# A change to a kernel

A Trainium2 kernel in raw Bass. Each change is traced through the code before it is run; then its result is given, and at the end why.

## The inputs

From the reference program:

~~~python
kernel_name = 'mk_audio_tower_d2_tok_audfeat1024_r4_0099a7'
~~~

The reference program's inputs, by name, type and shape:

~~~text
x: float32 [64, 256, 256]
L0_tok_conv_w: float32 [256, 256, 16]
L0_tok_conv_b: float32 [256]
L0_tok_proj_w: float32 [256, 768]
L0_tok_proj_b: float32 [256]
L0_tok_ln_g: float32 [256]
L0_tok_ln_b: float32 [256]
L0_tok_pos_table: float32 [4096, 256]
L0_attn_time_decay: float32 [256]
L0_attn_time_first: float32 [256]
L0_attn_time_mix_k: float32 [256]
L0_attn_time_mix_v: float32 [256]
L0_attn_time_mix_r: float32 [256]
L0_attn_Wk: float32 [256, 256]
L0_attn_Wv: float32 [256, 256]
L0_attn_Wr: float32 [256, 256]
L0_attn_Wo: float32 [256, 256]
L0_ffn_gate_w: float32 [256, 8]
L0_ffn_gate_b: float32 [8]
L0_ffn_expert_w: float32 [8, 256, 256]
L0_ffn_expert_b: float32 [8, 256]
L1_attn_w_ih_0: float32 [1024, 256]
L1_attn_w_hh_0: float32 [1024, 256]
L1_attn_b_0: float32 [1024]
L1_attn_w_ih_1: float32 [1024, 256]
L1_attn_w_hh_1: float32 [1024, 256]
L1_attn_b_1: float32 [1024]
L1_attn_proj_w: float32 [256, 256]
L1_attn_proj_b: float32 [256]
L1_attn_ln_g: float32 [256]
L1_attn_ln_b: float32 [256]
L1_ffn_w_gate: float32 [704, 256]
L1_ffn_w_up: float32 [704, 256]
L1_ffn_w_down: float32 [256, 704]
~~~

## The kernel

This version passes the check below. Parts that the changes do not touch are left out, as marked.

~~~python
from contextlib import ExitStack
import concourse.bass as bass
from concourse import mybir
F32 = mybir.dt.float32
I32 = mybir.dt.int32
ALU = mybir.AluOpType
ACT = mybir.ActivationFunctionType
AX_X = mybir.AxisListType.X
P = 128
SEQ, T, D = 64, 16, 256
BS = 16
ROWS = SEQ * T
TILES = ROWS // P
DC = D // P
CH = 4
CR = ROWS // CH
CT = CR // P
KQ = 4
G = 2
GR = ROWS // G
GT = GR // P
GS = SEQ // G
TP = T + 1
E = 8
INNER = 704
HALF = INNER // 2
IC = (INNER + P - 1) // P
GB = -(-2 * INNER // 512)
GU = 2 * INNER // P
WP = T - 2
BLK = 16
WN = -(-(GU * D + DC * INNER) // (WP * BLK)) * BLK
EPS = 1e-5
RSQRT_SEED = float(0x5F3759DF)
STICKY = 1.0 - 2.0 ** -23
MAGIC = 2.0 ** 22
def program(nc, a, out):
    with ExitStack() as ctx:
        def sb(name, shape, dt=F32):
            return ctx.enter_context(nc.sbuf_tensor(name, shape, dt))
        def sem(name):
            return ctx.enter_context(nc.semaphore(name))
# ... lines 43 to 70 left out
        lprojw = sb("lprojw", [P, DC, D])
        gatew = sb("gatew", [P, DC, E])
        expb = sb("expb", [E, D])
        wd_t = arena[:, 30848:32384].rearrange("p (c d) -> p c d", c=IC)
        ewm = arena[:, 26016:27104].rearrange("p (c r) -> p c r", c=DC)
        h = sb("h", [P, TILES, D])
        xn = sb("xn", [P, TILES, D])
        ident = sb("ident", [P, P])
        rows = sb("rows", [P, 6, D])
        pos = sb("pos", [P, D])
        gateb = sb("gateb", [P, E])
        cols = sb("cols", [P, 6, DC])
        ewu = sb("ewu", [P, 2, DC])
        lbias = arena[:, 12448:13472].rearrange("p (l m) -> p l m", l=2)
        bst = sb("bst", [P, TILES, 6])
        mv = sb("mv", [P, TILES, 2])
        rs = sb("rs", [P, 4, TILES])
        lg = sb("lg", [P, 3, GT, E])
        lgs = sb("lgs", [P, 3, GT])
        wT = sb("wT", [E, GR])
        ones8 = sb("ones8", [P, 1])
        hT = [sb("h0T", [P, 2, DC, SEQ]), sb("h1T", [P, 2, DC, SEQ])]
        hrow = sb("hrow", [P, 2, P])
        xstep = sb("xstep", [P, 2, DC, SEQ])
        cst = sb("cst", [P, 2, DC * SEQ])
        ff = arena[:, 21920:25440].rearrange("p (a i) -> p a i", a=5)
        ff_steps, ff_silu = ff[:, 3], ff[:, 4]
        ff_scale = arena[:, 25440:25440 + 3 * 2 * INNER // BLK]
        gat = ff[:, 0:2, 0:512]
        act = ff[:, 2:4, 0:512]
        ltmp = arena[:, 24736:25760].rearrange("p (l a b) -> p l a b", l=2, a=4)
        bsc = arena[:, 32384:32768].rearrange("p (a b) -> p a b", a=2)
        ps = ctx.enter_context(nc.psum_tensor("ps", [P, 8, 512], F32))
        yt = comb[:, :, :, :].rearrange("p a b c -> p (a b c)")[:, 0:2048].rearrange("p (c s t) -> p c s t", c=DC, s=SEQ)
        hqt = comb[:, :, :, :].rearrange("p a b c -> p (a b c)")[:, 2048:2048 + IC * P].rearrange("p (c r) -> p c r", c=IC)
        bscf = bsc[:, :, :].rearrange("p a b -> p (a b)")
# ... lines 107 to 109 left out
        xflat = xtp[:, :, :, :].rearrange("p c s t -> p (c s t)")
        wf_tmp, wf_x = xflat[:, 0:WN], xflat[:, WN:2 * WN]
        xtp4 = xflat[:, 0:2048].rearrange("p (j d) -> p j d", j=TILES)
# ... lines 113 to 179 left out
        xq_diff = sem("xq_diff")
# ... lines 181 to 186 left out
        wqt_ready = sem("wqt_ready")
        state_zero = sem("state_zero")
        l_sum = [sem("l0_sum"), sem("l1_sum")]
        l_pre = [sem("l0_pre"), sem("l1_pre")]
        l_act = [sem("l0_act"), sem("l1_act")]
        l_cell = [sem("l0_cell"), sem("l1_cell")]
        cell_part = [sem("l0_cell_part"), sem("l1_cell_part")]
        l_tanh = [sem("l0_tanh"), sem("l1_tanh")]
        l_h = [sem("l0_h"), sem("l1_h")]
        y_copied = sem("y_copied")
        lp_ready = sem("lp_ready")
        lp_bias = sem("lp_bias")
        gelu_ready = sem("gelu_ready")
        xq0_ready = sem("xq0_ready")
        xq_ready = sem("xq_ready")
        xqt_turned = sem("xqt_turned")
        xqt_ready = sem("xqt_ready")
        gu_ready = sem("gu_ready")
        silu_ready = sem("silu_ready")
        gu_used = sem("gu_used")
        hq_ready = sem("hq_ready")
# ... lines 208 to 211 left out
        dve_chain = sem("dve_chain")
        pool_chain = sem("pool_chain")
        act_chain = sem("act_chain")
        def ff_scales(j):
            n = INNER // BLK
            s = (j % 3) * 2 * n
            return ff_scale[:, s:s + n], ff_scale[:, s + n:s + 2 * n]
        def loads(c, q):
            return c // 2 + 1 - (c % 2 == 0 and q == 0)
        def bc(ap, shape):
            return ap.to_broadcast(shape)
        block = ctx.enter_context(nc.Block())
        @block.sync
        def _(sp):
            def load_convw(q):
                sp.dma_start(convw[:, q * 4:q * 4 + 4], a["convw"][:, q * 4:q * 4 + 4]).then_inc(convw_in[q], 16)
# ... lines 228 to 259 left out
            for s in range(2):
                sp.wait_ge(out_done[s], 8 * TILES)
        @block.gpsimd
        def _(pool):
            count = [0]
            def link(ins):
                count[0] += 1
                ins.then_inc(pool_chain, 1)
                pool.wait_ge(pool_chain, count[0])
            link(pool.memset(ident[:], 0.0))
            pool.affine_select(out=ident[:], in_=ident[:], compare_op=ALU.not_equal, fill=1.0, base=0,
                               pattern=[[-1, P]], channel_multiplier=1).then_inc(ident_made, 1)
            pool.memset(xtp[:, :, :, 0:1], 0.0).then_inc(pads_made, 1)
            pool.memset(hT[0][:], 0.0).then_inc(hT_ready[0], 1)
            pool.memset(hT[1][:, 1], 0.0).then_inc(hT_ready[1], 1)
            pool.memset(hT[1][:, 0], 0.0).then_inc(y_copied, 1)
            pool.memset(cst[:], 0.0).then_inc(state_zero, 1)
            def deviations(c):
                pool.wait_ge(mean_ready, c + 1)
                for u in range(4):
                    n = 4 * c + u
                    cc, r0 = u // 2, (u % 2) * P
                    if n >= 4:
                        pool.wait_ge(ss_ready, n - 3)
                    pool.tensor_tensor(
                        dev[:, n % 4], xin[:, c % 2, :, cc, r0:r0 + P],
                        bc(mean[:, c % 2, cc * CR + r0:cc * CR + r0 + P].unsqueeze(1), [P, BS, P]),
                        ALU.subtract).then_inc(dev_ready, 1)
            for c in range(CH):
                deviations(c)
                if c == 1:
                    pool.wait_ge(small_in, NSMALL * 16)
                    pool.tensor_tensor(pos[:], pos[:], rows[:, 2, :], ALU.add).then_inc(pos_ready, 1)
            pool.wait_ge(ss_ready, 4 * CH)
            pool.wait_ge(conv_ready, CH)
# ... lines 295 to 304 left out
            def differences(g):
                pool.wait_ge(xtp_ready, 2 * g + 2)
                if g:
                    pool.wait_ge(mix_ready, 6 * g)
                for cc in range(DC):
                    pool.tensor_tensor(dif[:, cc].rearrange("p (s t) -> p s t", t=T),
                                       xtp[:, cc, g * GS:(g + 1) * GS, 1:TP], xtp[:, cc, g * GS:(g + 1) * GS, 0:T],
                                       ALU.subtract).then_inc(dif_ready, 1)
# ... lines 313 to 321 left out
            def step_input(t, slot):
                for cc in range(DC):
                    ins = pool.tensor_copy(xstep[:, slot, cc], xt[:, cc, bass.ds(t * SEQ, SEQ)])
                ins.then_inc(xstep_ready, 1)
            def keep_state(t, slot):
                pool.wait_ge(hT_ready[1], t + 2)
                pool.tensor_copy(yt[:, :, :, bass.ds(t, 1)], hT[1][:, slot].unsqueeze(3)).then_inc(y_copied, 1)
            pool.wait_ge(xt3_ready, G)
            step_input(0, 0)
# ... lines 331 to 334 left out
            def weights_unit(p):
                pool.wait_ge(ffw_in, 32)
                pool.wait_ge(wq_inv, p + 1)
                pool.tensor_tensor(wf_x.rearrange("p (b k) -> p b k", k=BLK),
                                   w_ff.rearrange("p (b k) -> p b k", k=BLK)[:, bass.ds(p * (WN // BLK), WN // BLK)],
                                   bc(wf_inv.unsqueeze(2), [P, WN // BLK, BLK]), ALU.mult).then_inc(wq_unit, 1)
            def weights_round(p):
                pool.wait_ge(wq_magic, p + 1)
                pool.tensor_tensor(wf_x, wf_x, wf_tmp, ALU.add).then_inc(wq_sum, 1)
                pool.wait_ge(wq_sum, p + 1)
                pool.tensor_tensor(wf_x, wf_x, wf_tmp, ALU.subtract).then_inc(wq_diff, 1)
                pool.wait_ge(ffw_in, 32)
                pool.wait_ge(wq_diff, p + 1)
                pool.tensor_tensor(w_ff.rearrange("p (b k) -> p b k", k=BLK)[:, bass.ds(p * (WN // BLK), WN // BLK)],
                                   wf_x.rearrange("p (b k) -> p b k", k=BLK),
                                   bc(wf_scale[1].unsqueeze(2), [P, WN // BLK, BLK]), ALU.mult).then_inc(wq_ready, 1)
            pool.wait_ge(x_used, 1)
            step_input(2, 0)
# ... lines 353 to 362 left out
                    step_input(w + 2, w % 2)
                weights_unit(w - 1)
                weights_round(w - 1)
                keep_state(w - 1, (w - 1) % 2)
            keep_state(T - 2, 0)
            keep_state(T - 1, 1)
            for j in range(GT, TILES):
                pool.wait_ge(gelu_ready, j + 1)
                pool.tensor_tensor(xn[:, j], xn[:, j], xtp4[:, j], ALU.add).then_inc(skip_added, 1)
            def times_blocks(x, factors, n, ready):
                xb = x.rearrange("p (b k) -> p b k", k=BLK)
                pool.tensor_tensor(xb, xb, bc(factors.unsqueeze(2), [P, n // BLK, BLK]), ALU.mult).then_inc(ready, 1)
            def inner_unit(j):
                pool.wait_ge(hq_inv, j + 1)
                times_blocks(ff[:, j % 3], ff_scales(j)[1], INNER, hq_unit)
            def inner_scaled(j):
                pool.wait_ge(hq_diff, j + 1)
                times_blocks(ff[:, j % 3], ff_scales(j)[0], INNER, hq_ready)
            def residual(j):
                pool.wait_ge(down_copied, j + 1)
                pool.tensor_tensor(res[:, j % 2, 0:D], res[:, j % 2, 0:D], h[:, j], ALU.add).then_inc(res_ready, 1)
            inner_unit(0)
            inner_scaled(0)
            inner_unit(1)
            pool.wait_ge(xq_diff, 1)
            times_blocks(xn[:, GT:TILES].rearrange("p j d -> p (j d)"), bscf[:, 192:192 + GT * D // BLK], GT * D, xq_ready)
            for j in range(2, TILES):
# ... lines 390 to 396 left out
        def _(act_e):
            e = act_e
            NS = [0]
            def small(dst, src):
                NS[0] += 1
                e.dma_start(dst, src).then_inc(small_in, 16)
            e.wait_ge(x_in[0][KQ - 1], 16)
            small(cols[:], a["cols"])
# ... lines 405 to 414 left out
            def keep_conv(c):
                if c == 0:
                    e.wait_ge(small_in, NSMALL * 16)
                if c >= 2:
                    e.wait_ge(proj_ready, c - 1)
                e.wait_ge(conv_ready, c + 1)
                for o in range(DC):
                    e.activation(comb[:, c % 2, o], ps[:, 2 * (c % 2) + o, 0:CR], ACT.Identity,
                                 bias=cols[:, 0, o:o + 1]).then_inc(conv_used, 1)
            def deviation(c):
                e.wait_ge(ss_ready, 4 * c + 4)
                e.activation(comb[:, c % 2, 2:4], ss[:, c % 2], ACT.Sqrt, scale=1.0 / (BS - 1)).then_inc(std_ready, 1)
            def evacuate_xtp(c):
                e.wait_ge(xt1_turned, c + 1)
                if c == 0:
                    e.wait_ge(pads_made, 1)
                for cc in range(DC):
                    ins = e.activation(xtp[:, cc, c * 16:(c + 1) * 16, 1:TP],
                                 ps[:, 4 + c, cc * CR:(cc + 1) * CR].rearrange("p (s t) -> p s t", s=16),
                                 ACT.Identity)
                ins.then_inc(xtp_ready, 1)
# ... lines 436 to 447 left out
            e.wait_ge(act_chain, 1)
            e.activation(ewu[:, 0, :], ewu[:, 0, :], ACT.Exp, scale=-1.0).then_inc(decay_exp, 1)
            evacuate_xtp(0)
            evacuate_xtp(1)
            for g in range(G):
# ... lines 453 to 461 left out
                e.wait_ge(kvr_ready, 3 * g + 3)
                e.activation(er[:], ps[:, 4:6], ACT.Exp, scale=-1.0).then_inc(exp_ready, 1)
                if g == 0:
                    evacuate_xtp(2)
                    evacuate_xtp(3)
            for g in range(G):
                e.wait_ge(xt2_turned, g + 1)
                e.activation(xt[:, :, g * GR:(g + 1) * GR], ps[:, 6:8], ACT.Identity).then_inc(xt2_ready, 1)
                e.wait_ge(logits_max, g + 1)
                e.activation(lg[:, 1], lg[:, 0], ACT.Exp).then_inc(logits_exp, 1)
                e.wait_ge(gates_turned, g + 1)
                e.activation(wT[:], ps[0:E, 5], ACT.Identity).then_inc(wT_ready, 1)
                if g == 0:
                    for n in range(GT * E):
# ... lines 476 to 492 left out
            def lstm_act(l, n):
                e.wait_ge(l_pre[l], n)
                G_, A_ = gat[:, l], act[:, l]
                e.activation(A_[:, 0:256], G_[:, 0:256], ACT.Exp).then_inc(l_act[l], 1)
                e.activation(A_[:, 256:384], G_[:, 256:384], ACT.Tanh).then_inc(l_act[l], 1)
                e.activation(A_[:, 384:512], G_[:, 384:512], ACT.Tanh, scale=0.5).then_inc(l_act[l], 1)
            def lstm_tanh(l, n):
                e.wait_ge(l_cell[l], n)
                e.activation(ltmp[:, l, 3, :], cst[:, l], ACT.Tanh).then_inc(l_tanh[l], 1)
            def keep_turned(l, n, slot):
                e.wait_ge(h_turned[l], n)
                if l == 1:
                    e.wait_ge(y_copied, n)
                e.activation(hT[l][:, slot].rearrange("p c b -> p (c b)"), ps[:, 4 + l, 0:P], ACT.Identity
                             ).then_inc(hT_ready[l], 1)
            def lstm_wave(w, slot):
                lstm_act(0, w + 1)
                lstm_tanh(0, w + 1)
                keep_turned(0, w + 1, slot)
                lstm_act(1, w)
                lstm_tanh(1, w)
# ... lines 514 to 521 left out
            for w in (T - 2, T - 1):
                keep_turned(1, w - 1, w % 2)
                lstm_wave(w, w % 2)
            keep_turned(1, T - 1, 0)
            lstm_act(1, T)
            lstm_tanh(1, T)
            keep_turned(1, T, 1)
            def gelu(g):
                for j in range(GT * g, GT * g + GT):
                    e.wait_ge(lp_bias, j + 1)
                    e.activation(xtp4[:, j], xtp4[:, j], ACT.Gelu).then_inc(gelu_ready, 1)
            gelu(0)
            for n in range(6):
                e.wait_ge(wq_turned, n + 1)
                if n < 3:
                    w = min(4, GU - 4 * n)
                    for cc in range(DC):
                        ins = e.activation(wgu_t[:, cc, 512 * n:512 * n + P * w], ps[:, 4 + cc, 0:P * w], ACT.Identity)
                elif n < 5:
                    i = n - 3
                    ins = e.activation(wd_t[:, 2 * i:2 * i + 2, :].rearrange("p a b -> p (a b)"), ps[:, 4 + i], ACT.Identity)
                else:
                    e.activation(wd_t[:, 4, :], ps[:, 6, 0:D], ACT.Identity).then_inc(wqt_ready, 1)
                    ins = e.activation(wd_t[0:64, 5, :], ps[0:64, 6, D:2 * D], ACT.Identity)
                ins.then_inc(wqt_ready, 1)
            gelu(1)
            def keep_xq(i):
                e.wait_ge(xqt_turned, i + 1)
                e.activation(xt[:, :, 2 * i * P:(2 * i + 2) * P],
                             ps[:, 7 if i == 1 else 6].rearrange("p (c r) -> p c r", c=DC),
                             ACT.Identity).then_inc(xqt_ready, 1)
            def silu(j):
                e.wait_ge(gu_ready, j + 1)
                if j >= 1:
                    e.wait_ge(gu_used, j)
                e.activation(ff_silu, ps[:, GB * (j % 2):GB * (j % 2 + 1)].rearrange("p a b -> p (a b)")[:, 0:INNER],
                             ACT.Silu).then_inc(silu_ready, 1)
            keep_xq(0)
            keep_xq(1)
            silu(0)
            silu(1)
            silu(2)
            for j in range(TILES):
                e.wait_ge(hqt_turned, j + 1)
                if j:
                    e.wait_ge(down_ready, j)
                e.activation(hqt[:, 0:4, :].rearrange("p a b -> p (a b)"), ps[:, 6], ACT.Identity).then_inc(hqt_ready, 1)
                e.activation(hqt[:, 4, :], ps[:, 7, 0:P], ACT.Identity).then_inc(hqt_ready, 1)
                e.activation(hqt[0:64, 5, :], ps[0:64, 7, P:2 * P], ACT.Identity).then_inc(hqt_ready, 1)
                if j + 3 < TILES:
                    silu(j + 3)
                e.wait_ge(down_ready, j + 1)
                if j >= 2:
                    e.wait_ge(out_done[j % 2], 16 * (j // 2))
                e.activation(res[:, j % 2, 0:D], ps[:, 7, D:2 * D], ACT.Identity).then_inc(down_copied, 1)
                if j == 0:
                    keep_xq(2)
                    keep_xq(3)
        @block.vector
        def _(e):
            count = [0]
            def link(ins):
                count[0] += 1
                ins.then_inc(dve_chain, 1)
                e.wait_ge(dve_chain, count[0])
            def stats(src, j0, n):
                for j in range(j0, j0 + n):
                    e.bn_stats(bst[:, j], src(j)).then_inc(dve_chain, 1)
                count[0] += n
                e.wait_ge(dve_chain, count[0])
                for j in range(j0, j0 + n):
                    e.bn_aggr(mv[:, j], bst[:, j]).then_inc(dve_chain, 1)
                count[0] += n
                e.wait_ge(dve_chain, count[0])
            def rsqrt(j0, n):
                v, y, t = rs[:, 0, j0:j0 + n], rs[:, 1, j0:j0 + n], rs[:, 2, j0:j0 + n]
                link(e.tensor_scalar(v, mv[:, j0:j0 + n, 1], EPS, None, ALU.add))
                link(e.tensor_scalar(t.bitcast(I32), v.bitcast(I32), 1, None, ALU.logical_shift_right))
                link(e.tensor_scalar(y.bitcast(I32), t.bitcast(I32), -1.0, RSQRT_SEED, ALU.mult, ALU.add))
                for _ in range(3):
                    link(e.tensor_tensor(t, y, y, ALU.mult))
                    link(e.scalar_tensor_tensor(t, t, -0.5, v, ALU.mult, ALU.mult))
                    link(e.scalar_tensor_tensor(y, t, 1.5, y, ALU.add, ALU.mult))
            def normalize(dst, src, j):
                return e.tensor_scalar(dst, src, mv[:, j, 0:1], rs[:, 1, j:j + 1], ALU.subtract, ALU.mult)
            def layernorm(dst, src, j0, n, done):
                stats(src, j0, n)
                rsqrt(j0, n)
                for j in range(j0, j0 + n):
                    normalize(dst(j), src(j), j).then_inc(done, 1)
            def links(ins, last):
                ins.then_inc(dve_chain, 1)
                count[0] += 1
                if last:
                    e.wait_ge(dve_chain, count[0])
            def affine(src, tmp, gain, dst, offset, j0, n):
                for j in range(j0, j0 + n):
                    links(e.scalar_tensor_tensor(tmp(j), src(j), mv[:, j, 0:1], gain, ALU.subtract, ALU.mult),
                          j == j0 + n - 1)
                for j in range(j0, j0 + n):
                    links(e.scalar_tensor_tensor(dst(j), tmp(j), rs[:, 1, j:j + 1], offset(j), ALU.mult, ALU.add),
                          j == j0 + n - 1)
            def tok_stats(g):
                j0 = GT * g
                if g == 0:
                    e.wait_ge(small_in, NSMALL * 16)
                    e.wait_ge(pos_ready, 1)
                for j in range(j0, j0 + GT):
                    if j % 2 == 0:
                        e.wait_ge(proj_ready, j // 2 + 1)
                    links(e.tensor_tensor(h[:, j], ps[:, 4 + j // 2, (j % 2) * D:(j % 2 + 1) * D], rows[:, 0, :],
                                          ALU.add), j == j0 + GT - 1)
                stats(lambda j: h[:, j], j0, GT)
                rsqrt(j0, GT)
            def tok_rest(g):
                j0, hj, xj = GT * g, (lambda j: h[:, j]), (lambda j: xn[:, j])
                affine(hj, xj, rows[:, 1, :], hj, lambda j: pos[:], j0, GT)
                layernorm(xj, hj, j0, GT, xn1_ready)
            def sums(c):
                for q in range(KQ):
                    e.wait_ge(x_in[c % 2][q], 16 * loads(c, q))
                s = mean[:, c % 2]
                link(e.tensor_reduce(s, xin[:, c % 2].rearrange("p k c r -> p (c r) k"), AX_X, ALU.add))
                e.tensor_scalar(s, s, 1.0 / BS, None, ALU.mult).then_inc(mean_ready, 1)
            def maxima(c):
                if c >= 2:
                    e.wait_ge(proj_ready, c - 1)
                e.tensor_reduce(comb[:, c % 2, 4:6].rearrange("p c r -> p (c r)"),
                                xin[:, c % 2].rearrange("p k c r -> p (c r) k"), AX_X, ALU.max).then_inc(max_ready, 1)
            def square_sums(c):
                for u in range(4):
                    n = 4 * c + u
                    cc, r0 = u // 2, (u % 2) * P
                    if u == 0 and c >= 2:
                        e.wait_ge(std_ready, c - 1)
                    e.wait_ge(sq_ready, n + 1)
                    e.tensor_reduce(ss[:, c % 2, cc, r0:r0 + P], dev[:, n % 4].rearrange("p k r -> p r k"),
                                    AX_X, ALU.add).then_inc(ss_ready, 1)
            def first_chunk():
                def half(i):
                    return xin[:, 0, i * BS // 2:(i + 1) * BS // 2].rearrange("p k c r -> p (c r) k")
# ... lines 663 to 685 left out
            def mixes(g):
                if g:
                    e.wait_ge(kvr_ready, 3 * g)
                e.wait_ge(dif_ready, 2 * g + 2)
                for i, m in enumerate((xk, xv, xr)):
                    for cc in range(DC):
                        d = dif[:, cc].rearrange("p (s t) -> p s t", t=T)
                        x0 = xtp[:, cc, g * GS:(g + 1) * GS, 0:T]
                        e.scalar_tensor_tensor(m[:, cc].rearrange("p (s t) -> p s t", t=T), d,
                                               cols[:, 3 + i, cc:cc + 1], x0, ALU.mult, ALU.add).then_inc(mix_ready, 1)
            def weighted_values(g):
                e.wait_ge(exp_ready, 2 * g + 1)
                e.wait_ge(kvr_ready, 3 * g + 2)
                for cc in range(DC):
                    kk = ek[:, cc].rearrange("p (s t) -> p s t", t=TP)[:, :, 1:TP]
                    e.tensor_tensor(ekv[:, cc].rearrange("p (s t) -> p s t", t=TP)[:, :, 1:TP], kk,
                                    ps[:, 2 + cc].rearrange("p (s t) -> p s t", t=T), ALU.mult).then_inc(ekv_ready, 1)
            def scans(g):
                if g == 0:
                    e.wait_ge(decay_ready, 2)
                    e.wait_ge(pads_made, 3)
                e.wait_ge(ekv_ready, 2 * g + 2)
                for cc in range(DC):
                    links(e.tensor_tensor_scan(sbb[:, cc], ewm[:, cc], ek[:, cc], 0.0, ALU.mult, ALU.add), False)
                    links(e.tensor_tensor_scan(sa[:, cc], ewm[:, cc], ekv[:, cc], 0.0, ALU.mult, ALU.add), False)
# ... lines 711 to 715 left out
                def cur(b, cc):
                    return b[:, cc].rearrange("p (s t) -> p s t", t=TP)[:, :, 1:TP]
                def before(b, cc):
                    return b[:, cc].rearrange("p (s t) -> p s t", t=TP)[:, :, 0:T]
                def flat(b, cc):
                    return b[:, cc].rearrange("p (s t) -> p s t", t=T)
# ... lines 722 to 730 left out
            def add_rows(g):
                for i in range(0, GT, 2):
                    j = GT * g + i
                    links(e.tensor_tensor(h[:, j:j + 2].rearrange("p j d -> p (j d)"),
                                          h[:, j:j + 2].rearrange("p j d -> p (j d)"), ps[:, 6 + i // 2], ALU.add),
                          i == GT - 2)
            def after_wo(g):
                e.wait_ge(wo_ready, g + 1)
                add_rows(g)
                layernorm(lambda j: xn[:, j], lambda j: h[:, j], GT * g, GT, xn2_ready)
# ... lines 741 to 762 left out
            def expert_bias(g):
                e.wait_ge(ebias_ready, g + 1)
                for i in range(0, GT, 2):
                    j = GT * g + i
                    ins = e.tensor_tensor(h[:, j:j + 2].rearrange("p j d -> p (j d)"),
                                          h[:, j:j + 2].rearrange("p j d -> p (j d)"), ps[:, 6 + i // 2], ALU.add)
                    if i == 0:
                        link(ins)
                ins.then_inc(ebias_added, 1)
# ... lines 772 to 786 left out
            def third_norm(j0, n):
                layernorm(lambda j: xn[:, j], lambda j: h[:, j], j0, n, xn3_ready)
            def fp4(x, n, tmp, s, diff):
                nb = n // BLK
                xb = x.rearrange("p (b k) -> p b k", k=BLK)
                tb = tmp.rearrange("p (b k) -> p b k", k=BLK)
                scale, inv = bscf[:, s:s + nb], bscf[:, s + nb:s + 2 * nb]
                link(e.tensor_reduce(scale, xb, AX_X, ALU.max, apply_absolute_value=True))
                link(e.tensor_scalar(scale, scale, 1.0 / 6.0, 1e-12, ALU.mult, ALU.max))
                link(e.reciprocal(inv, scale))
                link(e.tensor_scalar(inv, inv, STICKY, None, ALU.mult))
                link(e.tensor_tensor(xb, xb, bc(inv.unsqueeze(2), [P, nb, BLK]), ALU.mult))
                link(e.tensor_scalar(tmp.bitcast(I32), x.bitcast(I32), 0x7F800000, 0x00400000,
                                     ALU.bitwise_and, ALU.bitwise_or))
                link(e.tensor_scalar(tmp, tmp, 1.5, MAGIC, ALU.max, ALU.mult))
                link(e.tensor_tensor(x, x, tmp, ALU.add))
                e.tensor_tensor(x, x, tmp, ALU.subtract).then_inc(diff, 1)
# ... lines 804 to 824 left out
            e.wait_ge(state_zero, 1)
            def lstm_pre(l, n, bank):
                e.wait_ge(l_sum[l], n)
                e.tensor_tensor(gat[:, l], ps[:, bank], lbias[:, l], ALU.add).then_inc(l_pre[l], 1)
            def lstm_cell(l, n):
                ei, ef, tg, to = (act[:, l, 128 * i:128 * (i + 1)] for i in range(4))
                e.wait_ge(l_act[l], n * 3 - 2)
                e.tensor_tensor(ltmp[:, l, 0], ef, cst[:, l], ALU.mult).then_inc(cell_part[l], 1)
                e.wait_ge(l_act[l], n * 3 - 1)
                e.tensor_tensor(ltmp[:, l, 1], ei, tg, ALU.mult).then_inc(cell_part[l], 1)
                e.wait_ge(cell_part[l], n * 3 - 1)
                e.tensor_tensor(cst[:, l], ltmp[:, l, 0], ltmp[:, l, 1], ALU.add).then_inc(l_cell[l], 1)
                e.wait_ge(l_act[l], n * 3)
                e.tensor_scalar(ltmp[:, l, 2], act[:, l, 384:512], 0.5, 0.5, ALU.mult, ALU.add).then_inc(cell_part[l], 1)
                e.wait_ge(l_tanh[l], n)
                e.wait_ge(cell_part[l], n * 3)
                e.tensor_tensor(hrow[:, l], ltmp[:, l, 2], ltmp[:, l, 3], ALU.mult).then_inc(l_h[l], 1)
            def weights_scale(p):
                xb = w_ff.rearrange("p (b k) -> p b k", k=BLK)[:, bass.ds(p * (WN // BLK), WN // BLK)]
                e.tensor_reduce(wf_scale[0], xb, AX_X, ALU.max, apply_absolute_value=True).then_inc(wq_part, 1)
                e.wait_ge(wq_part, p * 3 + 1)
                if not isinstance(p, int) or p:
                    e.wait_ge(wq_ready, p)
                e.tensor_scalar(wf_scale[1], wf_scale[0], 1.0 / 6.0, 1e-12, ALU.mult, ALU.max).then_inc(wq_part, 1)
                e.wait_ge(wq_part, p * 3 + 2)
                e.reciprocal(wf_inv, wf_scale[1]).then_inc(wq_part, 1)
                e.wait_ge(wq_part, p * 3 + 3)
                e.tensor_scalar(wf_inv, wf_inv, STICKY, None, ALU.mult).then_inc(wq_inv, 1)
            def weights_steps(p):
                e.wait_ge(wq_unit, p + 1)
                e.tensor_scalar(wf_tmp.bitcast(I32), wf_x.bitcast(I32), 0x7F800000, 0x00400000,
                                ALU.bitwise_and, ALU.bitwise_or).then_inc(wq_bits, 1)
                e.wait_ge(wq_bits, p + 1)
                e.tensor_scalar(wf_tmp, wf_tmp, 1.5, MAGIC, ALU.max, ALU.mult).then_inc(wq_magic, 1)
# ... lines 859 to 876 left out
                lstm_pre(1, t, 2 + (t - 1) % 2)
                lstm_cell(1, t)
                if t < WP:
                    weights_scale(t)
            lstm_pre(0, T, 1)
            lstm_cell(0, T)
            for n in (T - 1, T):
                lstm_pre(1, n, 2 + (n - 1) % 2)
                lstm_cell(1, n)
            def projection_bias(g):
                for j in range(GT * g, GT * g + GT):
                    e.wait_ge(lp_ready, j // 2 + 1)
                    e.tensor_tensor(xtp4[:, j], ps[:, j // 2, (j % 2) * D:(j % 2 + 1) * D], rows[:, 3, :],
                                    ALU.add).then_inc(lp_bias, 1)
            def lstm_norm(g):
                j0, xj = GT * g, (lambda j: xn[:, j])
                if g == 0:
                    e.wait_ge(offset_added, 1)
                    for j in range(j0, j0 + GT):
                        e.wait_ge(gelu_ready, j + 1)
                        links(e.tensor_tensor(xn[:, j], xn[:, j], xtp4[:, j], ALU.add), j == j0 + GT - 1)
                else:
                    e.wait_ge(skip_added, GT)
                stats(xj, j0, GT)
                rsqrt(j0, GT)
                affine(xj, lambda j: xtp4[:, j], rows[:, 4, :], lambda j: h[:, j], lambda j: h[:, j], j0, GT)
            def last_stats(g):
                stats(lambda j: h[:, j], GT * g, GT)
                rsqrt(GT * g, GT)
            def last_norm(g):
                j0 = GT * g
                for j in range(j0, j0 + GT):
                    links(normalize(xn[:, j], h[:, j], j), j == j0 + GT - 1)
            def quantise(g):
                j0 = GT * g
                fp4(xn[:, j0:j0 + GT].rearrange("p j d -> p (j d)"), GT * D,
                    xflat[:, j0 * D:(j0 + GT) * D], 192, xq_diff if g else dve_chain)
            def inner_scales(j):
                e.wait_ge(silu_ready, j + 1)
                if j >= 3:
                    e.wait_ge(hqt_turned, j - 2)
                x = ff[:, j % 3]
                e.tensor_tensor(x, ff_silu, ps[:, GB * (j % 2):GB * (j % 2 + 1)].rearrange("p a b -> p (a b)")[:, INNER:2 * INNER],
                                ALU.mult).then_inc(gu_used, 1)
                e.wait_ge(gu_used, j + 1)
                scale, inv = ff_scales(j)
                link(e.tensor_reduce(scale, x.rearrange("p (b k) -> p b k", k=BLK), AX_X, ALU.max,
                                     apply_absolute_value=True))
                link(e.tensor_scalar(scale, scale, 1.0 / 6.0, 1e-12, ALU.mult, ALU.max))
                link(e.reciprocal(inv, scale))
                e.tensor_scalar(inv, inv, STICKY, None, ALU.mult).then_inc(hq_inv, 1)
            def inner_round(j):
                e.wait_ge(hq_unit, j + 1)
                if j:
                    e.wait_ge(hq_diff, j)
                x, steps = ff[:, j % 3], ff_steps
                link(e.tensor_scalar(steps.bitcast(I32), x.bitcast(I32), 0x7F800000, 0x00400000,
                                     ALU.bitwise_and, ALU.bitwise_or))
                link(e.tensor_scalar(steps, steps, 1.5, MAGIC, ALU.max, ALU.mult))
                link(e.tensor_tensor(x, x, steps, ALU.add))
                e.tensor_tensor(x, x, steps, ALU.subtract).then_inc(hq_diff, 1)
            projection_bias(0)
            lstm_norm(0)
            projection_bias(1)
            last_stats(0)
            last_norm(0)
            quantise(0)
            count[0] += 1
            e.wait_ge(dve_chain, count[0])
            xb = xn[:, 0:GT].rearrange("p j (b k) -> p (j b) k", k=BLK)
            e.tensor_tensor(xb, xb, bc(bscf[:, 192:192 + GT * D // BLK].unsqueeze(2), [P, GT * D // BLK, BLK]),
                            ALU.mult).then_inc(xq0_ready, 1)
            e.wait_ge(xq0_ready, 1)
            lstm_norm(1)
            inner_scales(0)
            last_stats(1)
            inner_round(0)
            last_norm(1)
            inner_scales(1)
            quantise(1)
            for j in range(2, TILES):
                inner_scales(j)
                inner_round(j - 1)
            inner_round(TILES - 1)
        @block.tensor
        def _(e):
            def chain(dst, pairs):
                for i, (w, x) in enumerate(pairs):
                    ins = e.matmul(dst, w, x, start=(i == 0), stop=(i == len(pairs) - 1))
                return ins
            def tok(c):
                if c == 0:
                    e.wait_ge(small_in, NSMALL * 16)
                e.wait_ge(conv_used, 2 * c + 2)
                e.wait_ge(max_ready, c + 1)
                e.wait_ge(std_ready, c + 1)
                for i in range(2):
                    ins = chain(ps[:, 4 + c, i * D:(i + 1) * D],
                                [(comb[:, c % 2, k, i * P:(i + 1) * P], projw[:, k]) for k in range(6)])
                ins.then_inc(proj_ready, 1)
            def turn(c):
                if c == 0:
                    e.wait_ge(ident_made, 1)
                e.wait_ge(xn1_ready, 2 * c + 2)
                for cc in range(DC):
                    for i in range(2):
                        ins = e.transpose(ps[:, 4 + c, cc * CR + i * P:cc * CR + (i + 1) * P],
                                          xn[:, 2 * c + i, cc * P:(cc + 1) * P], ident[:])
                ins.then_inc(xt1_turned, 1)
# ... lines 986 to 1008 left out
            def kvr(g):
# ... lines 1010 to 1013 left out
                for i, m in enumerate((xk, xv, xr)):
                    e.wait_ge(mix_ready, 6 * g + 2 * i + 2)
                    if g:
                        if i == 1:
                            e.wait_ge(ekv_ready, 2 * g)
                        else:
                            e.wait_ge(exp_ready, 2 * g - 1 if i == 0 else 2 * g)
                    for o in range(DC):
                        ins = chain(ps[:, 2 * i + o],
                                    [(attw[:, i, cc, o * P:(o + 1) * P], m[:, cc]) for cc in range(DC)])
                    ins.then_inc(kvr_ready, 1)
            def wo(g):
                e.wait_ge(rw_ready, g + 1)
                if g == 0:
                    e.wait_ge(xtp_ready, CH)
                else:
                    e.wait_ge(ebias_added, g)
                for i in range(GT):
                    ins = chain(ps[:, 6 + i // 2, (i % 2) * D:(i % 2 + 1) * D],
                                [(rw[:, cc, i * P:(i + 1) * P], attw[:, 3, cc]) for cc in range(DC)])
                ins.then_inc(wo_ready, 1)
            def turn_group(g, done):
                for cc in range(DC):
                    for i in range(GT):
                        ins = e.transpose(ps[:, 6 + cc, i * P:(i + 1) * P],
                                          xn[:, GT * g + i, cc * P:(cc + 1) * P], ident[:])
                ins.then_inc(done, 1)
            def experts_of(g, n):
                i, ep = n // (E // 2), n % (E // 2)
                j = GT * g + i
                if g and n < 4:
                    e.wait_ge(expert_used[0], GT * E // 2 - 3 + n)
                elif n >= 4:
                    e.wait_ge(expert_used[g], n - 3)
                chain(ps[:, ep],
                      [(xt[:, cc, j * P:(j + 1) * P],
                        experts[:, cc, 2 * ep:2 * ep + 2].rearrange("p e d -> p (e d)")) for cc in range(DC)]
                      ).then_inc(expert_ready, 1)
# ... lines 1052 to 1099 left out
            def turn_weights():
                e.wait_ge(wq_ready, WP)
                for n in range(3):
                    if n:
                        e.wait_ge(wqt_ready, n)
                    for cc in range(DC):
                        for i in range(min(4, GU - 4 * n)):
                            ins = e.transpose(ps[:, 4 + cc, i * P:(i + 1) * P], w_gu[:, 4 * n + i, cc * P:(cc + 1) * P], ident[:])
                    ins.then_inc(wq_turned, 1)
                e.wait_ge(wqt_ready, 3)
                for i in range(3):
                    for k in range(2):
                        ic = 2 * i + k
                        w = min(P, INNER - ic * P)
                        for c in range(DC):
                            ins = e.transpose(ps[0:w, 4 + i, k * D + c * P:k * D + (c + 1) * P],
                                              w_dn[:, c, ic * P:ic * P + w], ident[:])
                    ins.then_inc(wq_turned, 1)
            def products(bank, w, src, start, stop):
                for cc in range(DC):
                    for u in range(DC):
                        ins = e.matmul(ps[u * SEQ:(u + 1) * SEQ, bank], src[:, cc], lstm_w[:, w, cc, u],
                                       start=(start and cc == 0), stop=(stop and cc == DC - 1))
                return ins
            def input_part(t, slot):
                e.wait_ge(xstep_ready, t + 1)
                products(slot, 0, xstep[:, slot], True, False).then_inc(x_used, 1)
            def recurrent0(t, slot):
                e.wait_ge(hT_ready[0], t + 1)
                products(slot, 1, hT[0][:, 1 - slot], False, True).then_inc(l_sum[0], 1)
            def layer1(t, slot):
                e.wait_ge(hT_ready[0], t + 2)
                products(2 + slot, 2, hT[0][:, slot], True, False)
                e.wait_ge(hT_ready[1], t + 1)
                products(2 + slot, 3, hT[1][:, 1 - slot], False, True).then_inc(l_sum[1], 1)
            def turn_state(l, n):
                e.wait_ge(l_h[l], n)
                e.transpose(ps[:, 4 + l, 0:P], hrow[:, l], ident[:]).then_inc(h_turned[l], 1)
# ... lines 1138 to 1153 left out
                recurrent0(t, t % 2)
                turn_state(1, t - 1)
                layer1(t - 1, (t - 1) % 2)
                turn_state(0, t + 1)
                if t + 1 < T:
                    input_part(t + 1, (t + 1) % 2)
            turn_state(1, T - 1)
            layer1(T - 1, 1)
            turn_state(1, T)
            e.wait_ge(y_copied, T + 1)
            for j in range(TILES):
                ins = chain(ps[:, j // 2, (j % 2) * D:(j % 2 + 1) * D],
                            [(yt[:, cc, 8 * j:8 * j + 8, :].rearrange("p s t -> p (s t)"), lprojw[:, cc])
                             for cc in range(DC)])
                if j % 2:
                    ins.then_inc(lp_ready, 1)
            turn_weights()
            def turn_xq(i):
                if i < 2:
                    e.wait_ge(xq0_ready, 1)
                else:
                    e.wait_ge(xq_ready, 1)
                    e.wait_ge(xqt_ready, i)
                for cc in range(DC):
                    for k in range(2):
                        ins = e.transpose(ps[:, 7 if i == 1 else 6, cc * D + k * P:cc * D + (k + 1) * P],
                                          xn[:, 2 * i + k, cc * P:(cc + 1) * P], ident[:])
                ins.then_inc(xqt_turned, 1)
            def gate_up(j):
                if j % 2 == 0:
                    e.wait_ge(xqt_ready, j // 2 + 1)
                if j >= 2:
                    e.wait_ge(gu_used, j - 1)
                for b in range(GB):
                    n = min(512, 2 * INNER - 512 * b)
                    ins = chain(ps[:, GB * (j % 2) + b, 0:n],
                                [(xt[:, cc, j * P:(j + 1) * P], wgu_t[:, cc, 512 * b:512 * b + n]) for cc in range(DC)])
                ins.then_inc(gu_ready, 1)
            e.wait_ge(wqt_ready, 7)
            turn_xq(0)
            turn_xq(1)
            gate_up(0)
            gate_up(1)
            gate_up(2)
            for j in range(TILES):
                e.wait_ge(hq_ready, j + 1)
                if j == 0:
                    e.wait_ge(xqt_ready, 2)
                else:
                    e.wait_ge(hqt_ready, 3 * j)
                    if j == 1:
                        e.wait_ge(xqt_ready, TILES // 2)
                for ic in range(IC):
                    w = min(P, INNER - ic * P)
# ... lines 1208 to 1215 left out
                pairs = [(hqt[0:min(P, INNER - ic * P), ic], wd_t[0:min(P, INNER - ic * P), ic]) for ic in range(IC)]
                chain(ps[:, 7, D:2 * D], pairs).then_inc(down_ready, 1)
                if j == 0:
                    turn_xq(2)
                    turn_xq(3)
NSMALL = 20
def kernel(**inputs):
# ... lines 1223 to 1226 left out
    def halves(w):
        return w.reshape(w.shape[0] // P, P, w.shape[1]).transpose(1, 0, 2)
    def column(v):
        return v.reshape(-1, P).T
    def gates_by_half(w):
        return w.reshape(P, DC, 4, DC, P).transpose(0, 1, 3, 2, 4).reshape(P, DC, DC, 4 * P)
# ... lines 1233 to 1262 left out
    aps = {k: nc.dram_tensor("in_" + k, v.shape, mybir.dt.from_np(v.dtype), kind="ExternalInput").ap() for k, v in arrays.items()}
    out = nc.dram_tensor("out", (TILES, P, D), F32, kind="ExternalOutput").ap()
# ... lines 1265 to 1268 left out
~~~

## The check

Each version is built for the chip and then run in the instruction-level simulator with its race detector on. The run must end, and the outputs must be finite and agree with the reference within bounds. A version can fail by a data race, a semaphore race, a deadlock, NaN or inf, wrong values, a read of memory that it has not written, or a refusal by the build. The simulator fills memory that was never written with NaN and refuses most reads of bytes that still belong to an earlier tile.

## Change 1, to the kernel above

~~~diff
--- before.py
+++ after.py
@@ -88,7 +88,7 @@
         lg = sb("lg", [P, 3, GT, E])
         lgs = sb("lgs", [P, 3, GT])
         wT = sb("wT", [E, GR])
-        ones8 = sb("ones8", [P, 1])
+        ones = sb("ones", [1, P])
         hT = [sb("h0T", [P, 2, DC, SEQ]), sb("h1T", [P, 2, DC, SEQ])]
         hrow = sb("hrow", [P, 2, P])
         xstep = sb("xstep", [P, 2, DC, SEQ])
@@ -195,7 +195,12 @@
         l_h = [sem("l0_h"), sem("l1_h")]
         y_copied = sem("y_copied")
         lp_ready = sem("lp_ready")
-        lp_bias = sem("lp_bias")
+        ones_made = sem("ones_made")
+        skip_scales = sem("skip_scales")
+        skip_normed = sem("skip_normed")
+        residual_added = sem("residual_added")
+        last_scales = sem("last_scales")
+        last_normed = sem("last_normed")
         gelu_ready = sem("gelu_ready")
         xq0_ready = sem("xq0_ready")
         xq_ready = sem("xq_ready")
@@ -274,6 +279,7 @@
             pool.memset(hT[1][:, 1], 0.0).then_inc(hT_ready[1], 1)
             pool.memset(hT[1][:, 0], 0.0).then_inc(y_copied, 1)
             pool.memset(cst[:], 0.0).then_inc(state_zero, 1)
+            pool.memset(ones[:], 1.0).then_inc(ones_made, 1)
             def deviations(c):
                 pool.wait_ge(mean_ready, c + 1)
                 for u in range(4):
@@ -369,6 +375,10 @@
             for j in range(GT, TILES):
                 pool.wait_ge(gelu_ready, j + 1)
                 pool.tensor_tensor(xn[:, j], xn[:, j], xtp4[:, j], ALU.add).then_inc(skip_added, 1)
+            for j in range(GT, TILES):
+                pool.wait_ge(skip_normed, j - GT + 1)
+                link(pool.tensor_tensor(xtp4[:, j], xtp4[:, j], rows[:, 4, :], ALU.mult))
+                pool.tensor_tensor(h[:, j], h[:, j], xtp4[:, j], ALU.add).then_inc(residual_added, 1)
             def times_blocks(x, factors, n, ready):
                 xb = x.rearrange("p (b k) -> p b k", k=BLK)
                 pool.tensor_tensor(xb, xb, bc(factors.unsqueeze(2), [P, n // BLK, BLK]), ALU.mult).then_inc(ready, 1)
@@ -528,9 +538,12 @@
             keep_turned(1, T, 1)
             def gelu(g):
                 for j in range(GT * g, GT * g + GT):
-                    e.wait_ge(lp_bias, j + 1)
-                    e.activation(xtp4[:, j], xtp4[:, j], ACT.Gelu).then_inc(gelu_ready, 1)
+                    e.wait_ge(lp_ready, j // 2 * 2 + 2)
+                    bank = 6 + j // 2 if j < GT else j // 2 - 2
+                    e.activation(xtp4[:, j], ps[:, bank, (j % 2) * D:(j % 2 + 1) * D], ACT.Gelu).then_inc(gelu_ready, 1)
             gelu(0)
+            gelu(1)
+            e.activation(lgs[:, 0], lgs[:, 1], ACT.Silu)
             for n in range(6):
                 e.wait_ge(wq_turned, n + 1)
                 if n < 3:
@@ -541,10 +554,9 @@
                     i = n - 3
                     ins = e.activation(wd_t[:, 2 * i:2 * i + 2, :].rearrange("p a b -> p (a b)"), ps[:, 4 + i], ACT.Identity)
                 else:
-                    e.activation(wd_t[:, 4, :], ps[:, 6, 0:D], ACT.Identity).then_inc(wqt_ready, 1)
-                    ins = e.activation(wd_t[0:64, 5, :], ps[0:64, 6, D:2 * D], ACT.Identity)
+                    e.activation(wd_t[:, 4, :], ps[:, 2, 0:D], ACT.Identity).then_inc(wqt_ready, 1)
+                    ins = e.activation(wd_t[0:64, 5, :], ps[0:64, 2, D:2 * D], ACT.Identity)
                 ins.then_inc(wqt_ready, 1)
-            gelu(1)
             def keep_xq(i):
                 e.wait_ge(xqt_turned, i + 1)
                 e.activation(xt[:, :, 2 * i * P:(2 * i + 2) * P],
@@ -558,8 +570,16 @@
                              ACT.Silu).then_inc(silu_ready, 1)
             keep_xq(0)
             keep_xq(1)
+            e.wait_ge(skip_scales, 1)
+            for j in range(GT, TILES):
+                e.activation(xtp4[:, j], xn[:, j], ACT.Identity, bias=rs[:, 3, j:j + 1], scale=rs[:, 1, j:j + 1]
+                             ).then_inc(skip_normed, 1)
             silu(0)
             silu(1)
+            e.wait_ge(last_scales, 1)
+            for j in range(GT, TILES):
+                e.activation(xn[:, j], h[:, j], ACT.Identity, bias=rs[:, 3, j:j + 1], scale=rs[:, 1, j:j + 1]
+                             ).then_inc(last_normed, 1)
             silu(2)
             for j in range(TILES):
                 e.wait_ge(hqt_turned, j + 1)
@@ -883,11 +903,9 @@
             for n in (T - 1, T):
                 lstm_pre(1, n, 2 + (n - 1) % 2)
                 lstm_cell(1, n)
-            def projection_bias(g):
-                for j in range(GT * g, GT * g + GT):
-                    e.wait_ge(lp_ready, j // 2 + 1)
-                    e.tensor_tensor(xtp4[:, j], ps[:, j // 2, (j % 2) * D:(j % 2 + 1) * D], rows[:, 3, :],
-                                    ALU.add).then_inc(lp_bias, 1)
+            def shift(done):
+                e.scalar_tensor_tensor(rs[:, 3, GT:TILES], mv[:, GT:TILES, 0], -1.0, rs[:, 1, GT:TILES], ALU.mult,
+                                       ALU.mult).then_inc(done, 1)
             def lstm_norm(g):
                 j0, xj = GT * g, (lambda j: xn[:, j])
                 if g == 0:
@@ -899,18 +917,18 @@
                     e.wait_ge(skip_added, GT)
                 stats(xj, j0, GT)
                 rsqrt(j0, GT)
+                if g:
+                    shift(skip_scales)
+                    return
                 affine(xj, lambda j: xtp4[:, j], rows[:, 4, :], lambda j: h[:, j], lambda j: h[:, j], j0, GT)
             def last_stats(g):
                 stats(lambda j: h[:, j], GT * g, GT)
                 rsqrt(GT * g, GT)
-            def last_norm(g):
-                j0 = GT * g
-                for j in range(j0, j0 + GT):
-                    links(normalize(xn[:, j], h[:, j], j), j == j0 + GT - 1)
-            def quantise(g):
-                j0 = GT * g
-                fp4(xn[:, j0:j0 + GT].rearrange("p j d -> p (j d)"), GT * D,
-                    xflat[:, j0 * D:(j0 + GT) * D], 192, xq_diff if g else dve_chain)
+            def last_norm(j0, n):
+                for j in range(j0, j0 + n):
+                    links(normalize(xn[:, j], h[:, j], j), j == j0 + n - 1)
+            def quantise(j0, n, s, diff):
+                fp4(xn[:, j0:j0 + n].rearrange("p j d -> p (j d)"), n * D, xflat[:, j0 * D:(j0 + n) * D], s, diff)
             def inner_scales(j):
                 e.wait_ge(silu_ready, j + 1)
                 if j >= 3:
@@ -935,25 +953,27 @@
                 link(e.tensor_scalar(steps, steps, 1.5, MAGIC, ALU.max, ALU.mult))
                 link(e.tensor_tensor(x, x, steps, ALU.add))
                 e.tensor_tensor(x, x, steps, ALU.subtract).then_inc(hq_diff, 1)
-            projection_bias(0)
             lstm_norm(0)
-            projection_bias(1)
             last_stats(0)
-            last_norm(0)
-            quantise(0)
-            count[0] += 1
-            e.wait_ge(dve_chain, count[0])
-            xb = xn[:, 0:GT].rearrange("p j (b k) -> p (j b) k", k=BLK)
-            e.tensor_tensor(xb, xb, bc(bscf[:, 192:192 + GT * D // BLK].unsqueeze(2), [P, GT * D // BLK, BLK]),
-                            ALU.mult).then_inc(xq0_ready, 1)
-            e.wait_ge(xq0_ready, 1)
+            last_norm(0, GT)
+            for i in range(2):
+                s = 192 + 64 * i
+                quantise(2 * i, 2, s, dve_chain)
+                count[0] += 1
+                e.wait_ge(dve_chain, count[0])
+                xb = xn[:, 2 * i:2 * i + 2].rearrange("p j (b k) -> p (j b) k", k=BLK)
+                e.tensor_tensor(xb, xb, bc(bscf[:, s:s + 2 * D // BLK].unsqueeze(2), [P, 2 * D // BLK, BLK]),
+                                ALU.mult).then_inc(xq0_ready, 1)
+            e.wait_ge(xq0_ready, 2)
             lstm_norm(1)
             inner_scales(0)
+            e.wait_ge(residual_added, GT)
             last_stats(1)
+            shift(last_scales)
             inner_round(0)
-            last_norm(1)
             inner_scales(1)
-            quantise(1)
+            e.wait_ge(last_normed, GT)
+            quantise(GT, GT, 192, xq_diff)
             for j in range(2, TILES):
                 inner_scales(j)
                 inner_round(j - 1)
@@ -1112,7 +1132,7 @@
                         ic = 2 * i + k
                         w = min(P, INNER - ic * P)
                         for c in range(DC):
-                            ins = e.transpose(ps[0:w, 4 + i, k * D + c * P:k * D + (c + 1) * P],
+                            ins = e.transpose(ps[0:w, 4 + i if i < 2 else 2, k * D + c * P:k * D + (c + 1) * P],
                                               w_dn[:, c, ic * P:ic * P + w], ident[:])
                     ins.then_inc(wq_turned, 1)
             def products(bank, w, src, start, stop):
@@ -1160,17 +1180,24 @@
             turn_state(1, T - 1)
             layer1(T - 1, 1)
             turn_state(1, T)
+            def projection_bias(j):
+                bank = 6 + j // 2 if j < GT else j // 2 - 2
+                dst = ps[:, bank, (j % 2) * D:(j % 2 + 1) * D]
+                e.matmul(dst, ones[:], rows[0:1, 3, :], start=True, stop=False)
+                return dst
+            e.wait_ge(ones_made, 1)
+            first = projection_bias(0)
             e.wait_ge(y_copied, T + 1)
             for j in range(TILES):
-                ins = chain(ps[:, j // 2, (j % 2) * D:(j % 2 + 1) * D],
-                            [(yt[:, cc, 8 * j:8 * j + 8, :].rearrange("p s t -> p (s t)"), lprojw[:, cc])
-                             for cc in range(DC)])
-                if j % 2:
-                    ins.then_inc(lp_ready, 1)
+                dst = projection_bias(j) if j else first
+                for cc in range(DC):
+                    ins = e.matmul(dst, yt[:, cc, 8 * j:8 * j + 8, :].rearrange("p s t -> p (s t)"), lprojw[:, cc],
+                                   start=False, stop=(cc == DC - 1))
+                ins.then_inc(lp_ready, 1)
             turn_weights()
             def turn_xq(i):
                 if i < 2:
-                    e.wait_ge(xq0_ready, 1)
+                    e.wait_ge(xq0_ready, i + 1)
                 else:
                     e.wait_ge(xq_ready, 1)
                     e.wait_ge(xqt_ready, i)
@@ -1191,9 +1218,9 @@
                 ins.then_inc(gu_ready, 1)
             e.wait_ge(wqt_ready, 7)
             turn_xq(0)
-            turn_xq(1)
             gate_up(0)
             gate_up(1)
+            turn_xq(1)
             gate_up(2)
             for j in range(TILES):
                 e.wait_ge(hq_ready, j + 1)
~~~

### Trace

1. The diff, in order.
- `ones8` [P,1] becomes `ones` [1,P].
- Semaphore `lp_bias` goes; `ones_made`, `skip_scales`, `skip_normed`, `residual_added`, `last_scales` and `last_normed` come.
- Pool: a memset of `ones`, and a gain and residual loop over tiles 4 to 7.
- Scalar: `gelu` reads PSUM banks 6, 7, 0, 1. `gelu(1)` moves up and a dummy Silu on `lgs` follows. The last `wd_t` evacuations read bank 2. Two Identity loops use `rs[:,3]` and `rs[:,1]`.
- Vector: `projection_bias` goes, `shift` comes, `last_norm` and `quantise` take ranges, and `xq0_ready` counts to 2.
- Tensor: bias by a K=1 matmul, `lp_ready` per tile, bank 2 for the third `w_dn` group, and `turn_xq(1)` after `gate_up(1)`.

2. `ones` and the bias matmul. Pool writes all of `ones[:]` and raises `ones_made` to 1, and the tensor queue waits for 1. The stationary operand is [1,128], the moving operand `rows[0:1, 3, :]` is [1,256], and the output is [128,256] fp32 in one bank. Both operands start at partition 0. `rows` arrived under `small_in`, which `tok(0)` waited for. The old add used `rows[:,3,:]` on all partitions, so the row is a broadcast and partition 0 carries the bias. No printed line uses `ones8`, and hidden lines are not guessed at. Growth is 508 bytes per partition.

3. Do two accumulation groups in one bank disturb each other? Tile 0 uses bank 6 columns 0:256: start=True, then two matmuls with start=False. Tile 1 starts at columns 256:512. The Trainium skill's PSUM page says such a start clears the bits of the whole bank and not the data. Tile 0's group is complete by then, because PE matmuls run in program order. Between `first = projection_bias(0)` and its continuation stands only a wait. Closed.

4. Are the banks free? For j=0..7 they are 6,6,7,7,0,0,1,1. During the printed LSTM code layer 0 uses 0/1, layer 1 uses 2/3 and the turns use 4/5. The last reader of bank 0 is `lstm_pre(0, 15, 0)`, and of bank 1 `lstm_pre(0, 16, 1)`. `turn_state(0, 16)` waited for `l_h[0]` 16, which Vector raises after both. Vector's printed bank 6/7 reads (`tok_stats`, `add_rows`, `expert_bias`) also precede those increments, so the early bias matmul is ordered after them.

5. `gelu`: j=0,1 wait for `lp_ready` 2, j=2,3 for 4, j=4,5 for 6, j=6,7 for 8. Each wait covers both halves of a bank, so no read meets a PE write in it. The PE then goes to banks 4, 5, 2. Bank 5 was read last by `keep_turned(1, T, 1)`, and `y_copied` at T+1=17 follows it: one memset plus 16 copies. Bank 2 was read last by `lstm_pre(1, 15, 2)`, before `l_h[1]`.

6. Does Scalar's write of `xtp4[:, 0]` overrun `wf_tmp` and `wf_x`? WN = ceil(4224/224)*16 = 304, so they occupy xflat 0:608, which is tiles 0 to 2. The last users are `weights_round(13)` on Pool and the `wq_magic` step on Vector before it. `keep_state` comes after that round on Pool's queue. Its first two instructions are closed by waits on `wq_sum` and `wq_diff`. The third reads `wf_x`, and the copies `keep_state(13..15)` follow. The last of these waits for `hT_ready[1]` 17, and each core takes its instructions in order. The final `y_copied` completes across all cores, so it covers the earlier share of every core. `lp_ready` inherits this.

7. Banks at `gate_up`. `gate_up(0)` writes 0 to 2 and `gate_up(1)` writes 3 to 5. `wqt_ready` 7 is five increments plus two, all after `gelu(1)` on Scalar, so banks 0, 1, 6, 7 have been read, and 2, 4, 5 evacuated. `turn_xq(0)` takes bank 6 and `turn_xq(1)` takes bank 7.

8. Dummy Silu: it reads `lgs[:, 1]`, whose writer would be in softmax, left out. Every printed ordering puts softmax far earlier, and the result in `lgs[:, 0]` has no printed later reader. This stays a small open risk.

9. `shift(skip_scales)`: `rs[:,1]` and `mv` come from linked steps. It gives -mean*rstd; Scalar computes x*rstd - mean*rstd, Pool multiplies by gain and adds `h`. That equals the old affine. `rs` has four planes, so index 3 is in bounds. The two Pool steps are linked through `pool_chain`, which is also counted by the first memset.

10. Could `last_stats(1)` overwrite `rs[:,1]`, or `shift(last_scales)` overwrite `rs[:,3]`, while Scalar reads them? Vector waits for `residual_added` 4. Pool raises that only after `skip_normed` 4, so all four Scalar reads are done. The same wait covers Pool's `h` writes before the stats. `h` tiles also need `offset_added`: Vector waited for it before `skip_scales`, so Pool inherits it.

11. Second Scalar loop: it writes `xn[:, 4..7]` after `last_scales` 1. Vector's stats of xn precede it, and Scalar's own earlier reads are covered by the same wait: Vector raises `last_scales` after `residual_added` 4, which Pool raises only after `skip_normed` 4. `quantise(GT, GT, 192, xq_diff)` waits for `last_normed` 4. Its scratch, xflat 1024:2048, is `xtp4[4..7]`, whose last Pool reads are under `residual_added`.

12. Scale slots: n=2 gives nb=32. i=0 uses 192:256 and i=1 uses 256:320, of 384. The final call uses 192:256 and 256:320 after `xq0_ready` 2 has closed the multiplies. Pool reads 192:256 after `xq_diff`. `fp4`'s last increment of `dve_chain` is matched by `count[0] += 1` and a wait. `turn_xq(0)` reads tiles 0, 1 at value 1; `turn_xq(1)` reads tiles 2, 3 at value 2.

13. Could the four queues lock?
- Scalar: keep_xq(0), keep_xq(1), `skip_scales`, silu(0), silu(1), `last_scales`, silu(2).
- `keep_xq(1)` needs `turn_xq(1)`, behind `gate_up(0)` and `(1)`, which need only `xqt_ready` 1.
- Vector raises `skip_scales` after `skip_added` 4, which needs only gelu. `inner_scales(0)` needs silu(0).
- Pool's loop needs `skip_normed`, then serves `inner_unit(0)`.
- Vector: `last_scales` precedes `inner_round(0)`; `inner_scales(1)` needs silu(1), which needs `gu_used` 1 and stands before Scalar's `last_scales` wait. `last_normed` follows.
- Pool's `xq_diff` wait follows `inner_unit(1)`, fed by `hq_inv` 2, raised before `quantise(1)`'s successor. `gate_up(2)` needs `xqt_ready` 2 and `gu_used` 1.
No cycle appears.

14. Forecast. No certain fault emerged. The riskiest new access is Vector's rewriting of `rs` planes that Scalar reads, closed by `e.wait_ge(residual_added, GT)`. The remaining doubt is the hidden writer of `lgs[:, 1]` and hidden uses of `ones8`. The version should pass.

Verdict before the run: it passes the check (chance of passing: 86 in 100).

### Result

The version passed the check.

## Why change 1 passed

A near version failed with a data race:

~~~text
PsumBankConflict: PSUM bank conflict (core 0): Activation READ(ps) and the earlier PE WRITE(ps) both use PSUM bank 6, partitions 0-31, and nothing orders them: the earlier instruction is PE instruction #782 and engine Activation is only synchronized with PE instructions through #779.
Prior Instruction I-3022 :  PE Matmult out=[dt.float32@ps_set+3328:[[4096, 128], [1, 256]]] in=[dt.float32@lprojw_set+256:[[512, 128], [1, 256]], dt.float32@comb_set+1152:[[3072, 128], [1, 128]]] start_tensor_calc=False stop_tensor_calc=True tile_size=(128, 128) tile_position=(0, 0)  update:S[lp_ready]++1
[cut]
~~~

From that version to this one:

~~~diff
--- before.py
+++ after.py
@@ -539,5 +539,5 @@
             def gelu(g):
                 for j in range(GT * g, GT * g + GT):
-                    e.wait_ge(lp_ready, j + 1)
+                    e.wait_ge(lp_ready, j // 2 * 2 + 2)
                     bank = 6 + j // 2 if j < GT else j // 2 - 2
                     e.activation(xtp4[:, j], ps[:, bank, (j % 2) * D:(j % 2 + 1) * D], ACT.Gelu).then_inc(gelu_ready, 1)
~~~

The easiest place to break is the hand-over of the bias-and-projection banks from the tensor queue to `gelu`. Tiles 0 and 1 share bank 6 in halves `(j % 2) * D`, and `lp_ready` now rises once per tile. This version waits `e.wait_ge(lp_ready, j // 2 * 2 + 2)`, giving 2, 2, 4, 4, 6, 6, 8, 8, so Scalar reads a bank only when both of its tiles are finished.

The near version waits `j + 1`. At j=0 that is 1, which releases Scalar while the PE may still be working on tile 1. The message fits: `ps_set+3328` is 6*512+256, the second half of bank 6. The operand `comb_set+1152` is 1024+128, so cc=1, j=1, the last matmul of tile 1 (#782). Scalar was synchronized through #779, likely tile 0's last matmul, with three more for tile 1. The reader is therefore likely `gelu` on tile 0, whose columns are disjoint from those written.

The rule is in the PSUM skill page and the message: two engines must be ordered per bank and quadrant, not per address. The page says a real overlap raises `PSUM_COLLISION` and spoils reads; the near version on a chip is not run. The original kernel raised `lp_ready` only at odd j, so its wait `j // 2 + 1` already meant a full bank.

The trace in hindsight. The forecast was right. Step 5 decided it: "Each wait covers both halves of a bank", which is exactly the line that separates the near version.

Step 13 is loose in "raised before `quantise(1)`'s successor": no call `quantise(1)` remains. `hq_inv` 2 comes from `inner_scales(1)`, ahead of `quantise(GT, GT, 192, xq_diff)`; its no-cycle conclusion stands.

Step 4 is incomplete: for banks 6 and 7 it lists Vector's reads but not Scalar's `xt2_ready` evacuation of `ps[:, 6:8]`. The pass shows no unordered pair there.

Step 8 and the `ones8` remark rested on left-out lines; the pass settles both for the simulator. Step 14 called the `rs` rewrite riskiest, though the near run broke at the bank hand-over.

To carry over. When a change moves a PSUM reader to another engine or makes a semaphore count tiles instead of tile pairs, recompute each wait so that every matmul into the shared bank and quadrant is ordered against each read of it, either finished before the read or issued only after the read is done, even when the columns are disjoint.
